# A change to a kernel

A Trainium2 kernel in raw Bass. Each change is traced through the code before it is run; then its result is given, and at the end why.

## The inputs

From the reference program:

~~~python
kernel_name = 'mk_adaln_ffn_d2_seqx_r8_5cb313'
~~~

The reference program's inputs, by name, type and shape:

~~~text
x: float32 [8, 128, 512]
itok_B_2_6: int32 [8]
condB_coeff: float32 [8]
mask_Bx4096x4096_ik1: int32 [8, 512, 512]
L0_cond_W_gate: float32 [1376, 512]
L0_cond_W_up: float32 [1376, 512]
L0_cond_W_down: float32 [512, 1376]
L0_cond_A_gate: float32 [1, 16, 16, 512]
L0_cond_B_gate: float32 [1, 16, 1376, 16]
L0_cond_A_up: float32 [1, 16, 16, 512]
L0_cond_B_up: float32 [1, 16, 1376, 16]
L0_cond_A_down: float32 [1, 16, 16, 1376]
L0_cond_B_down: float32 [1, 16, 512, 16]
L0_ffn_lora_A: float32 [8, 16, 512]
L0_ffn_lora_B: float32 [8, 512, 16]
L0_ffn_W: float32 [512, 512]
L0_ffn_bias: float32 [512]
L0_ffn_lora_weights: float32 [8]
L1_cond_W: float32 [512, 512]
L1_cond_b: float32 [512]
L1_ffn_A: float32 [64, 16, 512]
L1_ffn_B: float32 [64, 512, 16]
L1_ffn_Wr: float32 [64, 512]
~~~

## The kernel

This version passes the check below. Parts that the changes do not touch are left out, as marked.

~~~python
from contextlib import ExitStack
import numpy as np
import concourse.bass as bass
from concourse import mybir
F32 = mybir.dt.float32
F32R = mybir.dt.float32r
I32 = mybir.dt.int32
ALU = mybir.AluOpType
ACT = mybir.ActivationFunctionType
AX_X = mybir.AxisListType.X
P = 128
BATCH, SEQ, D = 8, 128, 512
T = BATCH * SEQ
KD = D // P
HALF = T // 2
PAIR = 2 * SEQ
NPAIR = BATCH // 2
F = 1376
FT = -(-F // P)
FPAD = FT * P
F_LAST = F - (FT - 1) * P
RANK = 16
ADAPTERS = 16
LORA_SCALE = 0.5
FFN_SCALE = 2.0
MOE_SCALE = 2.0
EXPERTS = 64
TOPK = 16
JT = EXPERTS * RANK // P
PREP = 5
ADD_AFTER = (2, 3, 5, 6, 9)
WC_RAW = 4
W0_AT = {(0, FT - 1): (0, 1), (1, 3): (2,), (1, 6): (3,)}
LAST_AFTER = (3, 5, 7)
NEG = -3.0e38
WARM_UP = 7
W_FIRST = 6
LAST = FT - 1
FIRST_EVICTED = ((0, 0), (1, 0), (LAST, 0), (LAST, 1), (0, 1), (1, 1))
FIRST_BANK = (4, 0, 2, 4, 6, 0)
AD_LOADS_AFTER = 3
AD_SPLITS_AFTER = (5, 6, 7, 8)
KB = 1024
AM_SLOTS = 4
H_ORDER = [(j + dj, s) for j in range(0, JT, AM_SLOTS) for s in range(2) for dj in range(AM_SLOTS)]
HALF_TAIL = len(H_ORDER) - AM_SLOTS
def build(nc, x_t, small_in, mask_w, w_gu, w_dn, a_gu, a_dn, b_three, b_gu, b_dn,
          lora_a, lora_b, w0_t, w1_t, bias1, wr_t, a_moe, b_moe, consts, out):
    with ExitStack() as ctx:
        base = -(-nc.sbuf_base // 32) * 32
        def sem(name):
            return ctx.enter_context(nc.semaphore(name))
        def at(name, shape, dtype, offset):
            return nc.alloc_sbuf_tensor_at(name, shape, dtype, offset=base + offset)
        R_CONST = 0
        R_X = R_CONST + 11 * KB // 4
        R_U = R_X + 32 * KB
        R_T = R_U + 40 * KB
        R_S = R_T + 8 * KB
        R_AD = R_S + 4 * KB
        R_ACT = R_AD + 32 * KB
        assert base + R_ACT + 88 * KB <= nc.sbuf_usable_end
        const_sb = at("const_sb", [P, 464], F32, R_CONST)
        block_mask = const_sb[:, 0:PAIR]
        ident = const_sb[:, PAIR:PAIR + P]
        ident2 = const_sb[:, PAIR + P:PAIR + P + EXPERTS]
        bias0_sb = const_sb[:, 448:448 + KD]
        lora_w_sb = const_sb[:, 448 + KD:448 + KD + 1]
        coeff_sb = const_sb[:, 448 + KD + 1:448 + KD + 1 + BATCH]
        small = R_CONST + 464 * 4
        small_sb = at("small_sb", [P, 64], I32, small)
        itok_own = small_sb[:, 0:NPAIR]
        itok_all = small_sb[:, NPAIR:NPAIR + BATCH]
        row_sb = small_sb[:, NPAIR + BATCH:NPAIR + BATCH + FT * NPAIR].rearrange("q (f p) -> q f p", p=NPAIR)
# ... lines 75 to 81 left out
        def slots(name, shape, dtype, offset):
            return [at(f"{name}{u}", shape, dtype, R_U + 20 * KB * (1 - u) + offset) for u in range(2)]
        x_hl = at("x_hl", [P, 2, KD, T], F32R, R_X)
        w_hl = slots("w_hl", [P, 2, KD, 2, P], F32R, 0)
        w_raw = slots("w_raw", [P, KD, 2, P], F32, 8 * KB)
        b_raw = slots("b_raw", [P, NPAIR, 2, P], F32, 12 * KB)
        b_st = slots("b_st", [P, NPAIR, 2, P], F32R, 16 * KB)
        t_st = at("t_st", [P, NPAIR, 2, PAIR], F32R, R_T)
        glu = at("glu", [P, 2, HALF], F32, R_S)
        act = at("act", [P, FT * 2 * T], F32R, R_ACT)
        st = R_ACT + 40 * KB
        x_raw = at("x_raw", [P, KD, T], F32, st)
        a_raw = at("a_raw", [P, BATCH, KD, 2, RANK], F32, st + 16 * KB)
        b_first = at("b_first", [P, NPAIR, 3, 2, P], F32, st + 20 * KB)
        t_raw = at("t_raw", [P, NPAIR, 2, PAIR], F32, st + 32 * KB)
        warm = at("warm", [P, P + 1], F32, R_S)
        w_last = at("w_last", [P, NPAIR, 2, KD, 2, P], F32R, R_AD)
# ... lines 99 to 105 left out
        last_hl = [at(f"last_hl{p}", [P, 2, D], F32R, place) for p, place in enumerate(
            (R_X + 24 * KB, R_X + 28 * KB, R_T, R_X + 16 * KB))]
        td_raw = at("td_raw", [P, NPAIR, PAIR], F32, R_S)
        d_hl = at("d_hl", [P, 2, KD, T], F32R, R_U)
        la_hl = at("la_hl", [P, 2, D], F32R, R_U + 20 * KB)
# ... lines 111 to 115 left out
        x2 = at("x2", [P, KD, T], F32, R_ACT + 56 * KB)
# ... lines 117 to 137 left out
        hg = [at(f"hg{n}", [P, 2, 2, T], F32R, place) for n, place in enumerate(
            (R_X + 16 * KB, R_ACT, R_ACT + 16 * KB, R_ACT + 32 * KB))]
        bm_raw = at("bm_raw", [P, 2, JT, P], F32, R_U + 32 * KB)
        bm_hl = at("bm_hl", [P, 2, 2, JT, P], F32R, R_AD + 16 * KB)
        ps = ctx.enter_context(nc.psum_tensor("ps", [P, 8, 512], F32))
# ... lines 143 to 186 left out
        gate_tr, late_banks_free = sem("gate_tr"), sem("late_banks_free")
        am_hi, am_lo, h_ready, hg_mul, hg_hi, hg_lo = (sem("am_hi"), sem("am_lo"), sem("h_ready"), sem("hg_mul"),
                                                      sem("hg_hi"), sem("hg_lo"))
        bm_hi, bm_lo, o_ready = sem("bm_hi"), sem("bm_lo"), sem("o_ready")
        def last_act(h, g):
            at0 = (FT - 1) * 2 * T + h * T + g * HALF
            return act[F_LAST:P, at0:at0 + HALF].rearrange("q (p n) -> q p n", p=2)
        def ranks(b):
            return slice(RANK * (b % 2), RANK * (b % 2) + RANK)
        def a_part(h, g, par):
            both = w_last[:, 2 * g:2 * g + 2, h].rearrange("q p k m f -> q p (k m) f")
            return both[:, :, :, F_LAST + RANK * par:F_LAST + RANK * par + RANK]
        def a_own(g, par):
            own = a_raw[:].rearrange("q (p two) k m r -> q p two (k m) r", two=2)
            return own[:, 2 * g:2 * g + 2, par]
        def w_last_own(p, h):
            return w_last[:, p, h, :, :, 0:F_LAST]
        def first_rows(n):
            return slice(0, F_LAST if FIRST_EVICTED[n][0] == LAST else P)
        def evicted(f, s):
            return FIRST_EVICTED.index((f, s)) if (f, s) in FIRST_EVICTED else 2 * f + 2 + s
        block = ctx.enter_context(nc.Block())
        @block.sync
        def _(sp):
            def load_x0(k):
                sp.dma_start(x_raw[:, k, 0:HALF], x_t[:, k, 0:HALF]).then_inc(dma_x0[k], 16)
            for h in range(2):
                sp.dma_start(x_raw[:, 0, h * PAIR:h * PAIR + PAIR],
                             x_t[:, 0, h * PAIR:h * PAIR + PAIR]).then_inc(dma_x0_pair[h], 16)
            sp.dma_start(w_raw[1][:, 0], w_gu[1, :, 0]).then_inc(dma_w_first[1][0], 16)
            load_x0(1)
# ... lines 218 to 224 left out
            def load_a(b, done):
                adapter = sp.value_load(itok_all[0:1, b:b + 1], min_val=0, max_val=ADAPTERS - 1)
                sp.dma_start(a_raw[:, b].rearrange("q k m r -> q (k m r)"),
                             a_gu[bass.ds(adapter, 1)]).then_inc(done, 16)
            for b in range(2):
                load_a(b, dma_a[0])
            for k in range(KD):
                sp.dma_start(x_raw[:, k, HALF:T], x_t[:, k, HALF:T]).then_inc(dma_x1[k], 16)
            sp.dma_start(const_sb[F_LAST:P, 0:PAIR], consts[F_LAST:P, 0:PAIR]).then_inc(dma_own, 16)
            for b in range(4, 6):
                load_a(b, dma_a[1])
            sp.dma_start(const_sb[:, PAIR:464], consts[:, PAIR:464]).then_inc(dma_const, 16)
            def load_tile(f, slot):
                sp.wait_ge(dma_b_first[1], 32)
                for made in (w_hi, w_lo):
                    sp.wait_ge(made, W_FIRST + f - 3)
                sp.dma_start(w_raw[slot][:], w_gu[bass.ds(f, 1)]).then_inc(dma_w[slot], 16)
# ... lines 242 to 253 left out
            def load_wd(f):
                sp.wait_ge(wd_hi, f - 1)
                sp.wait_ge(wd_lo, f - 1)
                sp.dma_start(wd_raw[:, f % 2], w_dn[f]).then_inc(dma_wd[f % 2], 16)
            def load_mask(b):
                if b >= WC_RAW:
                    sp.wait_ge(wc_lo, b - WC_RAW + 1)
                    sp.wait_ge(wc_hi, b - WC_RAW + 1)
                elif b == 3:
                    sp.wait_ge(w0_lo, KD)
                    sp.wait_ge(w0_hi, KD)
                sp.dma_start(wc_raw[b % WC_RAW][:].bitcast(I32), mask_w[b]).then_inc(dma_mask[b % WC_RAW], 16)
# ... lines 266 to 283 left out
            for s in range(2):
                half = slice(s * HALF, s * HALF + HALF)
                sp.dma_start(x2[:, :, half], x_t[:, :, half]).then_inc(dma_x2[s], 16)
            load_mask(6)
            load_mask(7)
            def load_am(j):
                if j >= 2:
                    sp.wait_ge(am_hi, j - 1)
                    sp.wait_ge(am_lo, j - 1)
                sp.dma_start(am_raw[:, j % 2], a_moe[j]).then_inc(dma_am[j % 2], 16)
            sp.wait_ge(wc_hi, 5)
            sp.wait_ge(wc_lo, 5)
            for j in range(4):
                load_am(j)
            sp.wait_ge(wc_hi, BATCH)
            sp.wait_ge(wc_lo, BATCH)
            for o in range(2):
                sp.dma_start(bm_raw[:, o], b_moe[o]).then_inc(dma_bm[o], 16)
            for j in range(4, JT):
                load_am(j)
            for o in range(2, KD):
                sp.wait_ge(bm_hi, o - 1)
                sp.wait_ge(bm_lo, o - 1)
                sp.dma_start(bm_raw[:, o % 2], b_moe[o]).then_inc(dma_bm[o % 2], 16)
            for n in range(2 * KD - 1):
                o, s = n // 2, n % 2
                sp.wait_ge(late_banks_free, 4 + n + 1)
                half = slice(s * HALF, s * HALF + HALF)
                sp.dma_start(out[o, :, half], x2[:, o, half]).then_inc(dma_out, 16)
            sp.wait_ge(late_banks_free, 4 + 2 * KD + 1)
            sp.dma_start(out[KD - 1, :, T - PAIR:T], x2[:, KD - 1, T - PAIR:T]).then_inc(dma_out, 16)
            sp.wait_ge(dma_out, 16 * 2 * KD)
            sp.wait_ge(dma_out_pair, 16)
        @block.gpsimd
        def _(pool):
            def load_a(g):
                for b in (4 * g + 2, 4 * g + 3):
                    adapter = pool.value_load(itok_all[0:1, b:b + 1], min_val=0, max_val=ADAPTERS - 1)
                    pool.dma_start(a_raw[:, b].rearrange("q k m r -> q (k m r)"),
                                   a_gu[bass.ds(adapter, 1)]).then_inc(dma_a_pool[g], 16)
            pool.wait_ge(dma_small, 16)
            load_a(0)
            nc.gpsimd.tensor_scalar(itok_first[:], itok_own, RANK, None, ALU.mult).then_inc(row_step, 1)
            pool.wait_ge(row_step, 1)
            nc.gpsimd.tensor_tensor(row_of[:], row_sb, itok_first[:].unsqueeze(1).broadcast_to([P, FT, NPAIR]),
                                    ALU.add).then_inc(row_step, 1)
            pool.wait_ge(row_step, 2)
            def load_b_first(g):
                for p in (2 * g, 2 * g + 1):
                    nc.gpsimd.indirect_dma_start(
                        b_first[0:F_LAST, p].rearrange("q u m f -> q (u m f)"), None, b_three,
                        bass.IndirectOffsetOnAxis(ap=row_of[0:F_LAST, 0, p:p + 1], axis=0)).then_inc(dma_b_first[g], 16)
            def load_b(f):
                for p in range(NPAIR):
                    nc.gpsimd.indirect_dma_start(
                        b_raw[f % 2][0:F_LAST, p].rearrange("q m f -> q (m f)"), None, b_gu,
                        bass.IndirectOffsetOnAxis(ap=row_of[0:F_LAST, f - 2, p:p + 1], axis=0)).then_inc(dma_b[f % 2], 16)
            def load_ad():
                for b in range(BATCH):
                    adapter = pool.value_load(itok_all[0:1, b:b + 1], min_val=0, max_val=ADAPTERS - 1)
                    pool.dma_start(ad_raw[:, b].rearrange("q f r -> q (f r)"),
                                   a_dn[bass.ds(adapter, 1)]).then_inc(dma_ad, 16)
            def split_ad(b):
                own = ad_st[:, :, b // 4, :, RANK * (b % 4):RANK * (b % 4) + RANK]
                nc.gpsimd.tensor_copy(own[:, :, 0], ad_raw[:, b]).then_inc(ad_hi, 1)
                pool.wait_ge(ad_hi, b + 1)
                nc.gpsimd.tensor_tensor(own[:, :, 1], ad_raw[:, b], own[:, :, 0].bitcast(F32),
                                        ALU.subtract).then_inc(ad_lo, 1)
# ... lines 352 to 375 left out
            def am_low(j):
                pool.wait_ge(am_hi, j + 1)
                nc.gpsimd.tensor_tensor(am_hl[:, j % AM_SLOTS, 1], am_raw[:, j % 2], am_hl[:, j % AM_SLOTS, 0].bitcast(F32),
                                        ALU.subtract).then_inc(am_lo, 1)
            def bm_low(o):
                pool.wait_ge(bm_hi, o + 1)
                nc.gpsimd.tensor_tensor(bm_hl[:, o % 2, 1], bm_raw[:, o % 2], bm_hl[:, o % 2, 0].bitcast(F32),
                                        ALU.subtract).then_inc(bm_lo, 1)
# ... lines 384 to 388 left out
        def _(act_e):
            def copy(out, in_):
                return nc.scalar.activation(out, in_, ACT.Copy)
            def x_high(k, s):
                if s == 0:
                    act_e.wait_ge(dma_x0[k], 16)
                else:
                    act_e.wait_ge(dma_x1[k], 16)
                half = slice(s * HALF, s * HALF + HALF)
                copy(x_hl[:, 0, k, half], x_raw[:, k, half]).then_inc(x_hi, 1)
            def w_high(f, slot, use):
                act_e.wait_ge(dma_w[slot], 16 * (use - 1))
                if isinstance(f, int) and f == 2:
                    act_e.wait_ge(w0_used, 1)
                else:
                    act_e.wait_ge(up_ready, 2 * f)
                copy(w_hl[slot][:, 0], w_raw[slot][:]).then_inc(w_hi, 1)
            def b_first_high(g):
                act_e.wait_ge(dma_b_first[g], 32)
                two = slice(2 * g, 2 * g + 2)
                for u, stack in enumerate((b_other, b_st[1], b_st[0])):
                    copy(stack[0:F_LAST, two], b_first[0:F_LAST, two, u]).then_inc(bf_hi, 1)
            def b_high(f, slot, use):
                act_e.wait_ge(dma_b[slot], 16 * NPAIR * (use - 1))
                if isinstance(f, int) and f == 2:
                    act_e.wait_ge(up_ready, evicted(LAST, 1) + 1)
                copy(b_st[slot][0:F_LAST], b_raw[slot][0:F_LAST]).then_inc(b_hi, 1)
            def silu(n, slot, bank, rows=slice(0, P)):
                act_e.wait_ge(gate_ready, n + 1)
                nc.scalar.activation(glu[rows, slot], ps[rows, bank], ACT.Silu).then_inc(silu_done, 1)
            def act_high(n, slot, f, s, rows=slice(0, P)):
                act_e.wait_ge(glu_done, n + 1)
                copy(act[rows, bass.ds(f * (2 * T) + s * HALF, HALF)], glu[rows, slot]).then_inc(act_hi, 1)
            def first_silu(n):
                if n >= 2:
                    act_e.wait_ge(act_lo, n - 1)
                silu(n, n % 2, FIRST_BANK[n], first_rows(n))
            def first_act_high(n):
                f, s = FIRST_EVICTED[n]
                act_high(n, n % 2, f, s, first_rows(n))
            def evacuate(f, u):
                for s in range(2):
                    act_e.wait_ge(act_lo, 2 * f + s + 1)
                    silu(2 * f + 2 + s, s, 4 * (1 - u) + 2 * s)
                    act_high(2 * f + 2 + s, s, f, s)
# ... lines 434 to 437 left out
            def w_first_high(u, ks, part):
                act_e.wait_ge(dma_w_first[u][part], 16)
                copy(w_hl[u][:, 0, ks], w_raw[u][:, ks]).then_inc(w_hi, 1)
            for h in range(2):
                pair = slice(h * PAIR, h * PAIR + PAIR)
                act_e.wait_ge(dma_x0_pair[h], 16)
                copy(x_hl[:, 0, 0, pair], x_raw[:, 0, pair]).then_inc(x_hi if h else x_pair_hi, 1)
            act_e.wait_ge(w_hi, 1)
            w_first_high(1, slice(0, 1), 0)
# ... lines 447 to 453 left out
            def w_last_high(p):
                act_e.wait_ge(dma_w_last, 16)
                copy(w_last_own(p, 0), w_last_raw[:, :, :, 0:F_LAST]).then_inc(wl_hi, 1)
            def a_high(g):
                act_e.wait_ge(dma_a[g], 32)
                act_e.wait_ge(dma_a_pool[g], 32)
                for par in range(2):
                    copy(a_part(0, g, par), a_own(g, par)).then_inc(wl_hi, 1)
# ... lines 462 to 466 left out
            def t_high(g):
                two = slice(2 * g, 2 * g + 2)
                act_e.wait_ge(t_masked, g + 1)
                for rows in (slice(0, 32), slice(64, 96)):
                    copy(t_st[rows, two], t_raw[0:32, two]).then_inc(t_hi, 1)
# ... lines 472 to 506 left out
            def wd_high(f):
                act_e.wait_ge(dma_wd[f % 2], 16 * (f // 2 + 1))
                if f < 2:
                    act_e.wait_ge(up_ready, 2 * FT)
                else:
                    act_e.wait_ge(down_tiles, f - 1)
                copy(wd_hl[:, f % 2, 0], wd_raw[:, f % 2]).then_inc(wd_hi, 1)
            def form(b):
                act_e.wait_ge(dma_mask[b % WC_RAW], 16 * (b // WC_RAW + 1))
                act_e.wait_ge(coeff_done, 2)
                wc = wc_raw[b % WC_RAW]
                nc.scalar.activation(wc[:], wc[:].bitcast(I32), ACT.Identity, bias=coeff_neg[:, b:b + 1],
                                     scale=coeff2[:, b:b + 1]).then_inc(wc_formed, 1)
            def wc_high(b):
                act_e.wait_ge(wc_added, b + 1)
                if b < 3:
                    act_e.wait_ge(down_tiles, 2 * b + 2)
                elif b == 3:
                    act_e.wait_ge(d_ready, 2 * KD)
                elif b == 4:
                    act_e.wait_ge(x2_ready, 2 * KD)
                else:
                    act_e.wait_ge(c_ready, b - PREP + 1)
                copy(wc_hl[b % PREP][:, 0], wc_raw[b % WC_RAW][:]).then_inc(wc_hi, 1)
            def xs_high(b):
                act_e.wait_ge(x2_done, KD if b < BATCH // 2 else 2 * KD)
                if b >= 2:
                    act_e.wait_ge(c_ready, b - 1)
                copy(xs_hl[:, b % 2, 0], x2[:, :, b * SEQ:b * SEQ + SEQ]).then_inc(xs_hi, 1)
            def ct_high(b):
                act_e.wait_ge(ct_ready, b + 1)
                copy(c_hl[:, 0, :, b * SEQ:b * SEQ + SEQ],
                     ps[:, 2 + b % 2].rearrange("p (o t) -> p o t", t=SEQ)).then_inc(ct_hi, 1)
            def am_high(j):
                act_e.wait_ge(dma_am[j % 2], 16 * (j // 2 + 1))
                if j < AM_SLOTS:
                    act_e.wait_ge(c_ready, 5)
                else:
                    act_e.wait_ge(h_ready, H_ORDER.index((j - AM_SLOTS, 1)) + 1)
                copy(am_hl[:, j % AM_SLOTS, 0], am_raw[:, j % 2]).then_inc(am_hi, 1)
            def s_copy(s):
                act_e.wait_ge(s_ready, s + 1)
                copy(s_sb[:], ps[:, 4]).then_inc(s_copied, 1)
            def exponent(s):
                act_e.wait_ge(shifted, s + 1)
                nc.scalar.activation(expo[:], expo[:], ACT.Exp).then_inc(exp_done, 1)
            def gate_copy(s):
                act_e.wait_ge(gate_tr, s + 1)
                copy(gate_x[:, s], ps[:, 6]).then_inc(late_banks_free, 2)
            wd_high(0)
            def w0_high(k):
                act_e.wait_ge(w0_sum, k + 1)
                copy(w0_hl[:, 0, k], w0_raw[:, k]).then_inc(w0_hi, 1)
            def td_copy(g):
                act_e.wait_ge(td_ready, g + 1)
                for h in range(2):
                    done = copy(td_raw[F_LAST:P, 2 * g + h], ps[32 * h:32 * h + 32, 4 + g, h * PAIR:h * PAIR + PAIR])
                done.then_inc(td_copied, 1)
            def td_high(g):
                act_e.wait_ge(td_masked, g + 1)
                copy(last_act(0, g), td_raw[F_LAST:P, 2 * g:2 * g + 2]).then_inc(td_hi, 1)
            def last_high(p):
                if p == 0:
                    act_e.wait_ge(dma_last, 16 * NPAIR)
                    act_e.wait_ge(dma_bd, 16 * NPAIR)
                if p == NPAIR - 1:
                    act_e.wait_ge(down_tiles, FT - 2)
                copy(last_hl[p][:, 0], last_raw[:, p]).then_inc(last_hi, 1)
# ... lines 575 to 593 left out
            for s in range(2):
                for o in range(KD):
                    act_e.wait_ge(d_ready, KD * s + o + 1)
                    copy(d_hl[:, 0, o, s * HALF:s * HALF + HALF], ps[:, 4 * s + o]).then_inc(d_hi, 1)
            act_e.wait_ge(dma_l1, 32)
            copy(wr_st[:, :, 0], wr_raw[:]).then_inc(wr_hi, 1)
# ... lines 600 to 617 left out
            ct_high(BATCH - 1)
            exponent(0)
            am_high(2)
            am_high(3)
            def hg_high(n):
                j, s = H_ORDER[n]
                act_e.wait_ge(hg_mul, n + 1)
                copy(hg[j // 2][:, j % 2, 0, s * HALF:s * HALF + HALF], hg_raw[:, n % 2]).then_inc(hg_hi, 1)
            def bm_high(o):
                act_e.wait_ge(dma_bm[o % 2], 16 * (o // 2 + 1))
                if o >= 2:
                    act_e.wait_ge(o_ready, 2 * o - 2)
                copy(bm_hl[:, o % 2, 0], bm_raw[:, o % 2]).then_inc(bm_hi, 1)
            s_copy(1)
            gate_copy(0)
            exponent(1)
            for n in range(4):
                hg_high(n)
            gate_copy(1)
            for n in range(4, 2 * JT):
                if 4 <= n < 8:
                    am_high(n)
                hg_high(n)
                if n in (8, 10):
                    bm_high((n - 8) // 2)
            for o in range(2, KD):
                bm_high(o)
            act_e.wait_ge(late_banks_free, 4 + 2 * KD)
            act_e.dma_start(out[KD - 1, :, HALF:T - PAIR], x2[:, KD - 1, HALF:T - PAIR]).then_inc(dma_out_pair, 16)
        @block.vector
        def _(dve):
            def low(out, whole, high):
                return nc.vector.tensor_tensor(out, whole, high.bitcast(F32), ALU.subtract)
            def x_low(k, s):
                n = KD * s + k
                dve.wait_ge(x_hi, n + 1)
                half = slice(s * HALF, s * HALF + HALF)
                low(x_hl[:, 1, k, half], x_raw[:, k, half], x_hl[:, 0, k, half]).then_inc(x_lo, 1)
            def w_low(f, slot):
                dve.wait_ge(w_hi, W_FIRST + f - 1)
                low(w_hl[slot][:, 1], w_raw[slot][:], w_hl[slot][:, 0]).then_inc(w_lo, 1)
            def b_low(f, slot):
                dve.wait_ge(b_hi, f - 1)
                rows = slice(64, 96)
                low(b_st[slot][rows], b_raw[slot][rows], b_st[slot][rows]).then_inc(b_lo, 1)
            def gate(n, slot, bank, rows=slice(0, P)):
                dve.wait_ge(silu_done, n + 1)
                dve.wait_ge(up_ready, n + 1)
                nc.vector.tensor_tensor(glu[rows, slot], glu[rows, slot], ps[rows, bank],
                                        ALU.mult).then_inc(glu_done, 1)
            def act_low(n, slot, f, s, rows=slice(0, P)):
                dve.wait_ge(act_hi, n + 1)
                low(act[rows, bass.ds(f * (2 * T) + T + s * HALF, HALF)], glu[rows, slot],
                    act[rows, bass.ds(f * (2 * T) + s * HALF, HALF)]).then_inc(act_lo, 1)
            def first_gate(n):
                gate(n, n % 2, FIRST_BANK[n] + 1, first_rows(n))
            def first_act_low(n):
                f, s = FIRST_EVICTED[n]
                act_low(n, n % 2, f, s, first_rows(n))
            def evacuate(f, u):
                for s in range(2):
                    gate(2 * f + 2 + s, s, 4 * (1 - u) + 2 * s + 1)
                    act_low(2 * f + 2 + s, s, f, s)
            nc.vector.memset(warm[:], 0.0).then_inc(warm_set, 1)
            def w_first_low(u, ks, n):
                dve.wait_ge(w_hi, n)
                low(w_hl[u][:, 1, ks], w_raw[u][:, ks], w_hl[u][:, 0, ks]).then_inc(w_lo, 1)
            dve.wait_ge(dma_w_first[0][0], 16)
            nc.vector.tensor_copy(w_hl[0][:, 0, 0:1], w_raw[0][:, 0:1]).then_inc(w_hi, 1)
            for h in range(2):
                pair = slice(h * PAIR, h * PAIR + PAIR)
                dve.wait_ge(x_hi if h else x_pair_hi, 1)
                low(x_hl[:, 1, 0, pair], x_raw[:, 0, pair], x_hl[:, 0, 0, pair]).then_inc(x_lo if h else x_pair_lo, 1)
                w_first_low(h, slice(0, 1), h + 1)
            x_low(1, 0)
# ... lines 693 to 698 left out
            def w_last_low(p, n):
                dve.wait_ge(wl_hi, n)
                low(w_last_own(p, 1), w_last_raw[:, :, :, 0:F_LAST], w_last_own(p, 0)).then_inc(wl_lo, 1)
            def a_low(g, n):
                for par in range(2):
                    dve.wait_ge(wl_hi, n + par)
                    low(a_part(1, g, par), a_own(g, par), a_part(0, g, par)).then_inc(wl_lo, 1)
# ... lines 706 to 710 left out
            def b_first_low(g):
                two, rows = slice(2 * g, 2 * g + 2), slice(64, 96)
                for u, stack in enumerate((b_other, b_st[1], b_st[0])):
                    dve.wait_ge(bf_hi, 3 * g + u + 1)
                    low(stack[rows, two], b_first[rows, two, u], stack[rows, two]).then_inc(bf_lo, 1)
# ... lines 716 to 718 left out
            def t_mask(g):
                dve.wait_ge(t_ready, g + 1)
                bank = FIRST_BANK[2 + g]
                own = block_mask[F_LAST:P].unsqueeze(1).broadcast_to([P - F_LAST, 2, PAIR])
                for m in range(2):
                    done = nc.vector.tensor_tensor(t_raw[0:32, 2 * g:2 * g + 2, m],
                                                   ps[F_LAST:P, bank + m].rearrange("q (p n) -> q p n", p=2),
                                                   own, ALU.mult)
                done.then_inc(t_masked, 1)
            def t_low(g):
                two = slice(2 * g, 2 * g + 2)
                dve.wait_ge(t_hi, 2 * g + 1)
                low(t_st[32:64, two], t_raw[0:32, two], t_st[0:32, two]).then_inc(t_lo, 1)
# ... lines 732 to 767 left out
            low(lb_hl[:, 1], lb_raw[:], lb_hl[:, 0]).then_inc(lora_lo, 1)
            nc.vector.tensor_scalar(coeff2[:], coeff_sb, 2.0, None, ALU.mult).then_inc(coeff_done, 1)
            nc.vector.tensor_scalar(coeff_neg[:], coeff_sb, -1.0, None, ALU.mult).then_inc(coeff_done, 1)
            evacuate(FT - 2, 1)
            def wd_low(f):
                dve.wait_ge(wd_hi, f + 1)
                low(wd_hl[:, f % 2, 1], wd_raw[:, f % 2], wd_hl[:, f % 2, 0]).then_inc(wd_lo, 1)
            dve.wait_ge(act_lo, 2 * FT)
            dve.wait_ge(dma_ffn_w, 16)
            def w0_add(k):
                dve.wait_ge(w0_ready, k + 1)
                nc.vector.tensor_tensor(w0_raw[:, k], w0_raw[:, k], ps[:, k % 2], ALU.add).then_inc(w0_sum, 1)
            def td_add(g):
                dve.wait_ge(td_copied, g + 1)
                for h in range(2):
                    own = td_raw[F_LAST:P, 2 * g + h]
                    done = nc.vector.tensor_tensor(own, own, ps[64 + 32 * h:96 + 32 * h, 4 + g, h * PAIR:h * PAIR + PAIR],
                                                   ALU.add)
                done.then_inc(td_summed, 1)
            def td_mask(g):
                dve.wait_ge(td_summed, g + 1)
                two = td_raw[F_LAST:P, 2 * g:2 * g + 2]
                own = block_mask[F_LAST:P].unsqueeze(1).broadcast_to([P - F_LAST, 2, PAIR])
                nc.vector.tensor_tensor(two, two, own, ALU.mult).then_inc(td_masked, 1)
            def td_low(g):
                dve.wait_ge(td_hi, g + 1)
                low(last_act(1, g), td_raw[F_LAST:P, 2 * g:2 * g + 2], last_act(0, g)).then_inc(td_lo, 1)
            def w0_low(k):
                dve.wait_ge(w0_hi, k + 1)
                low(w0_hl[:, 1, k], w0_raw[:, k], w0_hl[:, 0, k]).then_inc(w0_lo, 1)
            def last_low(p):
                dve.wait_ge(last_hi, p + 1)
                low(last_hl[p][:, 1], last_raw[:, p], last_hl[p][:, 0]).then_inc(last_lo, 1)
# ... lines 801 to 814 left out
            def x2_add(s):
                dve.wait_ge(dma_x2[s], 16)
                for o in range(KD):
                    half = slice(s * HALF, s * HALF + HALF)
                    dve.wait_ge(x2_ready, KD * s + o + 1)
                    nc.vector.scalar_tensor_tensor(x2[:, o, half], ps[:, 4 * s + o], bias0_sb[:, o:o + 1],
                                                   x2[:, o, half], ALU.add, ALU.add).then_inc(x2_done, 1)
            def wc_add(b):
                dve.wait_ge(wc_formed, b + 1)
                if b == 0:
                    dve.wait_ge(dma_cond_w, 16)
                wc = wc_raw[b % WC_RAW]
                nc.vector.tensor_tensor(wc[:], wc[:], w1_raw[:], ALU.add).then_inc(wc_added, 1)
            def wc_low(b):
                dve.wait_ge(wc_hi, b + 1)
                low(wc_hl[b % PREP][:, 1], wc_raw[b % WC_RAW][:], wc_hl[b % PREP][:, 0]).then_inc(wc_lo, 1)
            def wc_low_half(b, n):
                ks = slice(2 * n, 2 * n + 2)
                if n == 0:
                    dve.wait_ge(wc_hi, b + 1)
                done = low(wc_hl[b % PREP][:, 1, ks], wc_raw[b % WC_RAW][:, ks], wc_hl[b % PREP][:, 0, ks])
                if n == 1:
                    done.then_inc(wc_lo, 1)
            def xs_low(b):
                dve.wait_ge(xs_hi, b + 1)
                low(xs_hl[:, b % 2, 1], x2[:, :, b * SEQ:b * SEQ + SEQ], xs_hl[:, b % 2, 0]).then_inc(xs_lo, 1)
            def c_bias(b):
                dve.wait_ge(c_ready, b + 1)
                if b >= 2:
                    dve.wait_ge(ct_ready, b - 1)
                nc.vector.tensor_tensor(c_tok[:, b % 2], ps[:, b % 2], bias1_sb[:], ALU.add).then_inc(c_done, 1)
            def ct_low(b):
                dve.wait_ge(ct_hi, b + 1)
                cols = slice(b * SEQ, b * SEQ + SEQ)
                low(c_hl[:, 1, :, cols], ps[:, 2 + b % 2].rearrange("p (o t) -> p o t", t=SEQ),
                    c_hl[:, 0, :, cols]).then_inc(ct_lo, 1)
            steps = [0]
            def step(ins):
                steps[0] += 1
                ins.then_inc(top_step, 1)
                dve.wait_ge(top_step, steps[0])
            def route_first8(s):
                dve.wait_ge(score_ready, s + 1)
                step(nc.vector.tensor_copy(score[:], ps[:, 5, 0:4 * EXPERTS].rearrange("p (t e) -> p t e", t=4)))
                for t in range(4):
                    last = nc.vector.max(top8[:, t, 0], score[:, t])
                step(last)
                nc.vector.tensor_tensor(expo[:], score[:], top8[:, :, 0, 0:1].broadcast_to([P, 4, EXPERTS]),
                                        ALU.subtract).then_inc(shifted, 1)
                for t in range(4):
                    last = nc.vector.match_replace(left1[:, t], top8[:, t, 0], score[:, t], NEG)
                step(last)
            def route_next8():
                for t in range(4):
                    last = nc.vector.max(top8[:, t, 1], left1[:, t])
                step(last)
                for t in range(4):
                    last = nc.vector.match_replace(left2[:, t], top8[:, t, 1], left1[:, t], NEG)
                step(last)
                step(nc.vector.tensor_tensor(left2[:], left2[:], score[:], ALU.not_equal))
            def route_gates(s):
                dve.wait_ge(exp_done, s + 1)
                step(nc.vector.tensor_tensor(left1[:], expo[:], left2[:], ALU.mult))
                step(nc.vector.tensor_reduce(gate_sum[:], left1[:], AX_X, ALU.add))
                step(nc.vector.reciprocal(gate_inv[:], gate_sum[:]))
                if s:
                    dve.wait_ge(gate_tr, s)
                for t in range(4):
                    last = nc.vector.tensor_scalar(
                        gate2[:, t], left1[:, t].unsqueeze(1).broadcast_to([P, 2, EXPERTS]),
                        gate_inv[:, t:t + 1], MOE_SCALE, ALU.mult, ALU.mult)
                last.then_inc(gate_done, 1)
# ... lines 887 to 896 left out
            for s in range(2):
                for o in range(KD):
                    half = slice(s * HALF, s * HALF + HALF)
                    dve.wait_ge(d_hi, KD * s + o + 1)
                    low(d_hl[:, 1, o, half], ps[:, 4 * s + o], d_hl[:, 0, o, half]).then_inc(d_lo, 1)
# ... lines 902 to 928 left out
            def hg_gate(n):
                j, s = H_ORDER[n]
                dve.wait_ge(h_ready, n + 1)
                dve.wait_ge(late_banks_free, 2 * (s + 1))
                if n >= 2:
                    dve.wait_ge(hg_hi, n - 1)
                    dve.wait_ge(hg_lo, n - 1)
                nc.vector.tensor_tensor(hg_raw[:, n % 2], ps[:, n % 4], gate_x[:, s],
                                        ALU.mult).then_inc(hg_mul, 1)
            def hg_low(n):
                j, s = H_ORDER[n]
                half = slice(s * HALF, s * HALF + HALF)
                dve.wait_ge(hg_hi, n + 1)
                low(hg[j // 2][:, j % 2, 1, half], hg_raw[:, n % 2], hg[j // 2][:, j % 2, 0, half]).then_inc(hg_lo, 1)
            route_first8(1)
            hg_gate(0)
            hg_gate(1)
            hg_low(0)
            route_next8()
            hg_low(1)
            hg_gate(2)
            route_gates(1)
            hg_low(2)
            hg_gate(3)
            hg_low(3)
            for n in range(4, 2 * JT):
                hg_gate(n)
                if n >= 5:
                    hg_low(n - 1)
            hg_low(2 * JT - 1)
            for n in range(2 * KD - 1):
                o, s = n // 2, n % 2
                half = slice(s * HALF, s * HALF + HALF)
                dve.wait_ge(o_ready, n + 1)
                nc.vector.tensor_tensor(x2[:, o, half], ps[:, 4 + n % 4], x2[:, o, half], ALU.add)\
                    .then_inc(late_banks_free, 1)
            for h in range(2):
                pair = slice(HALF + h * PAIR, HALF + h * PAIR + PAIR)
                dve.wait_ge(o_ready, 2 * KD + h)
                nc.vector.tensor_tensor(x2[:, KD - 1, pair], ps[:, 7 - 3 * h, 0:PAIR], x2[:, KD - 1, pair], ALU.add)\
                    .then_inc(late_banks_free, 1)
        @block.tensor
        def _(pe):
            def mm3(out, w_high, w_low, m_high, m_low, start, stop):
                nc.tensor.matmul(out, w_high, m_high, start=start, stop=False)
                nc.tensor.matmul(out, w_high, m_low, start=False, stop=False)
                return nc.tensor.matmul(out, w_low, m_high, start=False, stop=stop)
            def halves(s):
                return slice(s * HALF, s * HALF + HALF)
            def project(slot, bank, s, first=False, part=range(KD)):
                for k in part:
                    if first:
                        pe.wait_ge(x_hi, KD * s + k + 1)
                        pe.wait_ge(x_lo, KD * s + k + 1)
                    m = bank % 2
                    last = mm3(ps[:, bank], w_hl[slot][:, 0, k, m], w_hl[slot][:, 1, k, m],
                               x_hl[:, 0, k, halves(s)], x_hl[:, 1, k, halves(s)], k == 0, False)
                return last
            def adapt(stack, bank, s, cols=P):
                m = bank % 2
                for h in range(2):
                    last = nc.tensor.matmul(ps[0:cols, bank, h * PAIR:h * PAIR + PAIR],
                                            stack[0:F_LAST, 2 * s + h, m, 0:cols], t_st[0:F_LAST, 2 * s + h, m],
                                            start=False, stop=h == 1, skip_group_check=cols < P)
                last.then_inc(up_ready if m else gate_ready, 1)
            pe.wait_ge(warm_set, 1)
            for _ in range(WARM_UP):
                nc.tensor.matmul(ps[:, 7, 0:P], warm[:, 0:P], warm[:, 0:P], start=True, stop=True)
            def project_first(u, k):
                n = 2 * min(k, 2) + u + 1
                pe.wait_ge(w_hi, n)
                pe.wait_ge(x_hi, k + 1)
                for m in range(2):
                    nc.tensor.matmul(ps[:, FIRST_BANK[u] + m], w_hl[u][:, 0, k, m], x_hl[:, 0, k, halves(0)],
                                     start=k == 0, stop=False)
                pe.wait_ge(x_lo, k + 1)
                for m in range(2):
                    nc.tensor.matmul(ps[:, FIRST_BANK[u] + m], w_hl[u][:, 0, k, m], x_hl[:, 1, k, halves(0)],
                                     start=False, stop=False)
                pe.wait_ge(w_lo, n)
                for m in range(2):
                    nc.tensor.matmul(ps[:, FIRST_BANK[u] + m], w_hl[u][:, 1, k, m], x_hl[:, 0, k, halves(0)],
                                     start=False, stop=False)
            def project_last(s):
                bank = FIRST_BANK[2 + s]
                pe.wait_ge(wl_hi, 4 * s + 4)
                pe.wait_ge(wl_lo, 4 * s + 4)
                for m in range(2):
                    if s == 1:
                        pe.wait_ge(glu_done if m else silu_done, 1)
                    for p in (2 * s, 2 * s + 1):
                        cols = slice(p * PAIR, p * PAIR + PAIR)
                        for k in range(KD):
                            last = mm3(ps[:, bank + m, PAIR * (p % 2):PAIR * (p % 2) + PAIR],
                                       w_last[:, p, 0, k, m], w_last[:, p, 1, k, m],
                                       x_hl[:, 0, k, cols], x_hl[:, 1, k, cols],
                                       k == 0 and p % 2 == 0, k == KD - 1 and p % 2 == 1)
                last.then_inc(t_ready, 1)
            def adapt_first(n):
                f, s = FIRST_EVICTED[n]
                for m in range(2):
                    if f == LAST:
                        adapt(b_st[0], FIRST_BANK[n] + m, s, F_LAST)
                    else:
                        adapt(b_st[1] if f else b_other, FIRST_BANK[n] + m, s)
            def project_pair(h):
                pair = slice(h * PAIR, h * PAIR + PAIR)
                def pass_of(part_w, part_x):
                    for m in range(2):
                        nc.tensor.matmul(ps[:, FIRST_BANK[0] + m, pair], w_hl[0][:, part_w, 0, m], x_hl[:, part_x, 0, pair],
                                         start=h == part_w == part_x == 0, stop=False)
# ... lines 1040 to 1073 left out
            def tile(f, u):
                bank = 4 * (1 - u)
                for s in range(2):
                    pe.wait_ge(silu_done, 2 * f + s)
                    project(u, bank + 2 * s, s)
                    pe.wait_ge(glu_done, 2 * f + s)
                    project(u, bank + 2 * s + 1, s)
                pe.wait_ge(b_hi, f - 1)
                pe.wait_ge(b_lo, f - 1)
                for s in range(2):
                    for m in range(2):
                        adapt(b_st[u], bank + 2 * s + m, s)
# ... lines 1086 to 1091 left out
            def act_part(f, h, lo, n):
                at0 = f * 2 * T + h * T + lo
                return act[:, at0:at0 + n]
# ... lines 1095 to 1098 left out
            for g in range(2):
                for n, f in enumerate(by_eviction):
# ... lines 1101 to 1109 left out
                    for k in W0_AT.get((g, n), ()):
# ... lines 1111 to 1117 left out
                        mm3(ps[:, k % 2], la_hl[:, 0, cols], la_hl[:, 1, cols], lb_hl[:, 0], lb_hl[:, 1], True,
                            True).then_inc(w0_ready, 1)
            pe.wait_ge(glu_done, 2 * FT)
            for f in range(FT - 1):
# ... lines 1122 to 1169 left out
            def turn(b):
                pe.wait_ge(c_done, b + 1)
                if b >= 2:
                    pe.wait_ge(ct_lo, b - 1)
                for o in range(KD):
                    last = nc.tensor.transpose(ps[:, 2 + b % 2, o * SEQ:o * SEQ + SEQ],
                                               c_tok[:, b % 2, o * P:o * P + P], ident)
                last.then_inc(ct_ready, 1)
            def scores(s):
                pe.wait_ge(ct_hi, 4 * s + 4)
                pe.wait_ge(ct_lo, 4 * s + 4)
                pe.wait_ge(x2_done, 2 * KD)
                pe.wait_ge(wr_hi, 1)
                pe.wait_ge(wr_lo, 1)
                for k in range(KD):
                    for h in range(2):
                        last = nc.tensor.matmul(ps[:, 4], wr_st[:, k].rearrange("p h e -> p (h e)"),
                                                c_hl[:, h, k, halves(s)], start=(k == 0 and h == 0),
                                                stop=(k == KD - 1 and h == 1))
                last.then_inc(s_ready, 1)
            def turn_scores(s):
                pe.wait_ge(s_copied, s + 1)
                for t in range(4):
                    last = nc.tensor.matmul(ps[:, 5, t * EXPERTS:(t + 1) * EXPERTS], s_sb[:, t * P:t * P + P],
                                            ident2, start=True, stop=True)
                last.then_inc(score_ready, 1)
            def turn_gates(s):
                pe.wait_ge(gate_done, s + 1)
                if s:
                    pe.wait_ge(late_banks_free, 2)
                for t in range(4):
                    last = nc.tensor.transpose(ps[:, 6, t * P:t * P + P],
                                               gate2[:, t].rearrange("p c e -> p (c e)"), ident)
                last.then_inc(gate_tr, 1)
            def experts(n, part=range(KD)):
                j, s = H_ORDER[n]
                pe.wait_ge(am_hi, j + 1)
                pe.wait_ge(am_lo, j + 1)
                if n >= 4:
                    pe.wait_ge(hg_mul, n - 3)
                for k in part:
                    last = mm3(ps[:, n % 4], am_hl[:, j % AM_SLOTS, 0, k], am_hl[:, j % AM_SLOTS, 1, k],
                               c_hl[:, 0, k, halves(s)], c_hl[:, 1, k, halves(s)], k == 0, k == KD - 1)
                    if k == KD - 1:
                        last.then_inc(h_ready, 1)
            cond(0)
            for b in range(1, BATCH):
                cond(b)
                if b == 5:
                    scores(0)
                turn(b - 1)
                if b == 6:
                    turn_scores(0)
            pe.wait_ge(c_done, BATCH - 1)
            experts(0, range(1))
            turn(BATCH - 1)
            experts(0, range(1, KD))
            scores(1)
            experts(1)
            turn_scores(1)
            turn_gates(0)
            pe.wait_ge(ct_lo, BATCH)
            experts(2)
            experts(3)
            experts(4)
            experts(5)
            turn_gates(1)
            for n in range(6, 2 * JT):
                experts(n)
            def combine(o, u, s, bank, cols):
                for j in range(JT):
                    last = mm3(bank, bm_hl[:, u, 0, j], bm_hl[:, u, 1, j],
                               hg[j // 2][:, j % 2, 0, cols], hg[j // 2][:, j % 2, 1, cols], j == 0, j == JT - 1)
                last.then_inc(o_ready, 1)
            for o in range(KD):
                u = o % 2
                pe.wait_ge(bm_hi, o + 1)
                pe.wait_ge(bm_lo, o + 1)
                for s in range(2):
                    pe.wait_ge(late_banks_free, 2 * o + s + 1)
                    pe.wait_ge(hg_lo, HALF_TAIL + AM_SLOTS * s)
                    if 2 * o + s < 2 * KD - 1:
                        combine(o, u, s, ps[:, 4 + 2 * u + s], halves(s))
            for h in range(2):
                if h == 1:
                    pe.wait_ge(late_banks_free, 4 + 5)
                combine(KD - 1, 1, 1, ps[:, 7 - 3 * h, 0:PAIR], slice(HALF + h * PAIR, HALF + h * PAIR + PAIR))
def constants():
    row, col = np.arange(P)[:, None], np.arange(PAIR)[None, :]
    own = (row % 32) // RANK == col // SEQ
    eye = np.eye(P)
    return np.concatenate([LORA_SCALE * own, eye, eye[:, :EXPERTS] + eye[:, EXPERTS:]], 1).astype(np.float32)
def rows_of_tiles():
    row = np.arange(P)[:, None, None] % RANK
    tile = ADAPTERS * RANK * np.arange(FT)[None, :, None]
    return np.broadcast_to(row + tile, (P, FT, NPAIR)).astype(np.int32)
def columns(width, parts):
    filled = sum(v.shape[1] for v in parts)
    return np.concatenate(parts + [np.zeros((P, width - filled), parts[0].dtype)], 1)
def features_first(w, tiles):
    return w.T.reshape(tiles, P, -1).transpose(1, 0, 2)
def kernel(x, itok_B_2_6, condB_coeff, mask_Bx4096x4096_ik1, L0_cond_W_gate, L0_cond_W_up, L0_cond_W_down,
           L0_cond_A_gate, L0_cond_B_gate, L0_cond_A_up, L0_cond_B_up, L0_cond_A_down, L0_cond_B_down,
           L0_ffn_lora_A, L0_ffn_lora_B, L0_ffn_W, L0_ffn_bias, L0_ffn_lora_weights, L1_cond_W, L1_cond_b,
           L1_ffn_A, L1_ffn_B, L1_ffn_Wr):
    import concourse.bacc as bacc
    from concourse.bass_utils import run_bass_kernel_spmd
    def pad_f(w, axis):
        widths = [(0, 0)] * w.ndim
        widths[axis] = (0, FPAD - F)
        return np.pad(w, widths)
    a = {k: np.asarray(v) for k, v in locals().items() if isinstance(v, np.ndarray) or hasattr(v, "dtype")}
    w_gu = np.stack([pad_f(a["L0_cond_W_gate"], 0), pad_f(a["L0_cond_W_up"], 0)])
    w_gu = w_gu.reshape(2, FT, P, KD, P).transpose(1, 4, 3, 0, 2)
# ... lines 1284 to 1288 left out
    ins = {
        "x_t": features_first(a["x"].reshape(T, D), KD),
        "small_in": columns(64, [np.tile(np.repeat(itok.reshape(NPAIR, 2).T, RANK, axis=0), (4, 1)),
# ... lines 1292 to 1309 left out
        "wr_t": features_first(a["L1_ffn_Wr"], KD),
        "a_moe": a["L1_ffn_A"].transpose(1, 0, 2).reshape(JT, P, KD, P).transpose(0, 3, 2, 1),
        "b_moe": a["L1_ffn_B"].transpose(2, 0, 1).reshape(JT, P, KD, P).transpose(2, 1, 0, 3),
        "consts": columns(464, [constants(), a["L0_ffn_bias"].reshape(KD, P).T,
                                np.repeat(a["L0_ffn_lora_weights"], RANK).reshape(P, 1),
                                np.broadcast_to(a["condB_coeff"].reshape(1, BATCH), (P, BATCH))]),
    }
    ins = {k: np.ascontiguousarray(v) for k, v in ins.items()}
    nc = bacc.Bacc("TRN2", target_bir_lowering=False, num_devices=1)
    args = [nc.dram_tensor(k, v.shape, mybir.dt.from_np(v.dtype), kind="ExternalInput").ap() for k, v in ins.items()]
    out = nc.dram_tensor("out", (KD, P, T), F32, kind="ExternalOutput").ap()
# ... lines 1321 to 1324 left out
~~~

## The check

Each version is built for the chip and then run in the instruction-level simulator with its race detector on. The run must end, and the outputs must be finite and agree with the reference within bounds. A version can fail by a data race, a semaphore race, a deadlock, NaN or inf, wrong values, a read of memory that it has not written, or a refusal by the build. The simulator fills memory that was never written with NaN and refuses most reads of bytes that still belong to an earlier tile.

## Change 1, to the kernel above

~~~diff
--- before.py
+++ after.py
@@ -44,6 +44,7 @@
 AM_SLOTS = 4
 H_ORDER = [(j + dj, s) for j in range(0, JT, AM_SLOTS) for s in range(2) for dj in range(AM_SLOTS)]
 HALF_TAIL = len(H_ORDER) - AM_SLOTS
+LAST_TILES = (JT - 2, JT - 1)
 def build(nc, x_t, small_in, mask_w, w_gu, w_dn, a_gu, a_dn, b_three, b_gu, b_dn,
           lora_a, lora_b, w0_t, w1_t, bias1, wr_t, a_moe, b_moe, consts, out):
     with ExitStack() as ctx:
@@ -310,7 +311,7 @@
                 sp.wait_ge(late_banks_free, 4 + n + 1)
                 half = slice(s * HALF, s * HALF + HALF)
                 sp.dma_start(out[o, :, half], x2[:, o, half]).then_inc(dma_out, 16)
-            sp.wait_ge(late_banks_free, 4 + 2 * KD + 1)
+            sp.wait_ge(late_banks_free, 4 + 2 * KD + 2)
             sp.dma_start(out[KD - 1, :, T - PAIR:T], x2[:, KD - 1, T - PAIR:T]).then_inc(dma_out, 16)
             sp.wait_ge(dma_out, 16 * 2 * KD)
             sp.wait_ge(dma_out_pair, 16)
@@ -642,7 +643,7 @@
                     bm_high((n - 8) // 2)
             for o in range(2, KD):
                 bm_high(o)
-            act_e.wait_ge(late_banks_free, 4 + 2 * KD)
+            act_e.wait_ge(late_banks_free, 4 + 2 * KD + 1)
             act_e.dma_start(out[KD - 1, :, HALF:T - PAIR], x2[:, KD - 1, HALF:T - PAIR]).then_inc(dma_out_pair, 16)
         @block.vector
         def _(dve):
@@ -956,7 +957,7 @@
                 if n >= 5:
                     hg_low(n - 1)
             hg_low(2 * JT - 1)
-            for n in range(2 * KD - 1):
+            for n in range(2 * KD):
                 o, s = n // 2, n % 2
                 half = slice(s * HALF, s * HALF + HALF)
                 dve.wait_ge(o_ready, n + 1)
@@ -964,8 +965,9 @@
                     .then_inc(late_banks_free, 1)
             for h in range(2):
                 pair = slice(HALF + h * PAIR, HALF + h * PAIR + PAIR)
-                dve.wait_ge(o_ready, 2 * KD + h)
-                nc.vector.tensor_tensor(x2[:, KD - 1, pair], ps[:, 7 - 3 * h, 0:PAIR], x2[:, KD - 1, pair], ALU.add)\
+                dve.wait_ge(o_ready, 2 * KD + h + 1)
+                dve.wait_ge(late_banks_free, 4 + 2 * KD)
+                nc.vector.tensor_tensor(x2[:, KD - 1, pair], ps[:, 4 + h, 0:PAIR], x2[:, KD - 1, pair], ALU.add)\
                     .then_inc(late_banks_free, 1)
         @block.tensor
         def _(pe):
@@ -1236,10 +1238,17 @@
             turn_gates(1)
             for n in range(6, 2 * JT):
                 experts(n)
-            def combine(o, u, s, bank, cols):
-                for j in range(JT):
-                    last = mm3(bank, bm_hl[:, u, 0, j], bm_hl[:, u, 1, j],
-                               hg[j // 2][:, j % 2, 0, cols], hg[j // 2][:, j % 2, 1, cols], j == 0, j == JT - 1)
+            def combine(o, u, s, tiles=range(JT)):
+                bank = ps[:, 4 + 2 * u + s]
+                for j in tiles:
+                    last = mm3(bank, bm_hl[:, u, 0, j], bm_hl[:, u, 1, j], hg[j // 2][:, j % 2, 0, halves(s)],
+                               hg[j // 2][:, j % 2, 1, halves(s)], j == 0, j == tiles[-1])
+                return last
+            def combine_pair(h):
+                cols = slice(HALF + h * PAIR, HALF + h * PAIR + PAIR)
+                for j in LAST_TILES:
+                    last = mm3(ps[:, 4 + h, 0:PAIR], bm_hl[:, 1, 0, j], bm_hl[:, 1, 1, j], hg[j // 2][:, j % 2, 0, cols],
+                               hg[j // 2][:, j % 2, 1, cols], j == LAST_TILES[0], j == LAST_TILES[-1])
                 last.then_inc(o_ready, 1)
             for o in range(KD):
                 u = o % 2
@@ -1249,11 +1258,11 @@
                     pe.wait_ge(late_banks_free, 2 * o + s + 1)
                     pe.wait_ge(hg_lo, HALF_TAIL + AM_SLOTS * s)
                     if 2 * o + s < 2 * KD - 1:
-                        combine(o, u, s, ps[:, 4 + 2 * u + s], halves(s))
+                        combine(o, u, s).then_inc(o_ready, 1)
+            combine(KD - 1, 1, 1, range(LAST_TILES[0])).then_inc(o_ready, 1)
             for h in range(2):
-                if h == 1:
-                    pe.wait_ge(late_banks_free, 4 + 5)
-                combine(KD - 1, 1, 1, ps[:, 7 - 3 * h, 0:PAIR], slice(HALF + h * PAIR, HALF + h * PAIR + PAIR))
+                pe.wait_ge(late_banks_free, 4 + 4 + h + 1)
+                combine_pair(h)
 def constants():
     row, col = np.arange(P)[:, None], np.arange(PAIR)[None, :]
     own = (row % 32) // RANK == col // SEQ
~~~

### Trace

1. The hunks in order.
- New constant `LAST_TILES = (JT - 2, JT - 1)`. With JT = 64*16/128 = 8 it is (6, 7).
- SP: the wait before the final store of `out[KD-1, :, T-PAIR:T]` goes from 4+8+1 = 13 to 14 on `late_banks_free`.
- ACT: the wait before its store of columns `HALF:T-PAIR` goes from 12 to 13.
- DVE: the full-half add loop runs n = 0..7 instead of 0..6. It touches PSUM bank 7 and `x2[:, 3, 512:1024]` at n = 7.
- DVE: the pair adds wait `o_ready` 9 and 10 and `late_banks_free` 12. They read banks 4 and 5 (before: 7 and 4).
- PE: `combine` takes `tiles`, derives its bank and returns `last`. `combine_pair(h)` is new and handles tiles 6 and 7 into bank 4+h.
- PE: the loop attaches `then_inc(o_ready, 1)` outside `combine`. The tail becomes a partial combine of tiles 0..5, then two pairs behind waits of 9 and 10.

2. Who increments `late_banks_free`? ACT's `gate_copy(0)` and `gate_copy(1)` add 2 each, giving 4. DVE then adds 1 per full-half add: n = 0 gives 5, n = 3 gives 8, n = 4 gives 9, n = 5 gives 10, n = 6 gives 11, n = 7 gives 12. The pairs give 13 and 14. Could a DVE increment come before ACT's second +2 and blur a value? Before the output adds, `hg_gate` with s = 1 waits `late_banks_free` 2*(1+1) = 4, so both ACT increments have landed before 5 is possible. Every value above 4 has one meaning.

3. `o_ready` counts. The PE loop covers 2*o+s = 0..6 with one increment each, 1..7. The trip o = 3, s = 1 runs only its waits, since 7 < 7 is false. Then `combine(KD - 1, 1, 1, range(LAST_TILES[0])).then_inc(o_ready, 1)` gives 8, and the pairs give 9 and 10. DVE n = 7 waits 8, and the pair waits `2 * KD + h + 1` are 9 and 10. The counts agree. The Trainium skill's TensorE page says MATMULs start and complete in program order, so an increment on the last matmul covers the whole group.

4. Banks in the loop, with `bank = ps[:, 4 + 2 * u + s]`. (0,0) is bank 4, (0,1) 5, (1,0) 6, (1,1) 7, (2,0) 4, (2,1) 5, (3,0) 6. DVE reads `ps[:, 4 + n % 4]`, the same list. The reuse wait is `2 * o + s + 1`: for (2,0) it is 5, the n = 0 add of bank 4; for (3,0) it is 7, the n = 2 add of bank 6.

5. Does the partial combine overwrite bank 7 too early? Its bank is 4+2+1 = 7, whose previous tenant is n = 3, read by the add that gives 8. The wait lives in the loop's last trip: o = 3, s = 1 waits `late_banks_free` 8 although it issues nothing there. The same trip waits `hg_lo` 12+4 = 16, all of `hg`. The partial combine follows directly on that queue, so both waits protect it. `bm_hl` slot 1 for o = 3 is covered by `bm_hi` and `bm_lo` 4.

6. The pair banks. `pe.wait_ge(late_banks_free, 4 + 4 + h + 1)` is 9 for h = 0 and 10 for h = 1. Bank 4 last held n = 4, freed at 9; bank 5 last held n = 5, freed at 10. Could a pair's matmuls meet DVE in one bank, a PSUM collision? While PE writes bank 4, DVE can be on n = 5, 6 or 7, in banks 5, 6 and 7. While PE writes bank 5, DVE can be on n = 6, n = 7 or pair 0, in banks 6, 7 and 4. Pair 1 reads bank 5 only after `o_ready` 10. No bank is shared at any point.

7. Accumulation flags. Partial: `j == 0` starts and `j == tiles[-1]` = 5 stops; for `range(JT)` the last is 7. Pair: start at j = 6, stop at j = 7. The start clears the written-bits of the whole bank, but the groups earlier in banks 4 and 5 are complete and already read, and each pair has its own bank. `mm3` starts only on its first matmul, and its other two accumulate into the same columns. Only columns 0:256 are written and only 0:256 are read.

8. Same-engine hazard on `x2`. The n = 7 add writes `x2[:, 3, 512:1024]`, then the pair adds read and rewrite 512:768 and 768:1024. The Vector page warns that issue order does not make such a read-after-write safe. The added `dve.wait_ge(late_banks_free, 4 + 2 * KD)` is 12, reached exactly by the n = 7 add's completion. Pair 0 itself adds 1, but only after it has passed that wait, and pair 1 touches other columns than pair 0. This closes the dependency.

9. Stores. ACT stores columns 512:768 of row 3 after 13, pair 0's increment. Could 13 come from pair 1? VectorE is strict FIFO and pair 1 follows pair 0, so 13 is pair 0. SP stores 768:1024 after 14, pair 1. Had ACT stayed at 12, it would have read the partial sum, but it was raised. SP's loop still has seven stores, n = 0..6, each waiting 4+n+1; n = 6 stores `x2[:, 3, 0:512]` after 11, and later adds write only from 512 up. `dma_out` reaches 7*16+16 = 128 = 16*2*4, and `dma_out_pair` reaches 16.

10. Progress. PE needs 9 and 10 after issuing groups up to `o_ready` 8. DVE adds n = 4 and n = 5 need only 5 and 6. DVE n = 7 needs 8, issued before either pair wait. The pair adds need 9 and 10, which PE supplies. The other `o_ready` waiter printed is `bm_high` with `2 * o - 2` = 2 and 4, supplied by groups 1..4 as before. There is no cycle.

11. Arithmetic. `x2` gets tiles 0..5 for columns 512:1024, then tiles 6 and 7 for 512:768 from bank 4 and for 768:1024 from bank 5. Both pairs use `bm_hl[:, 1]` (o = 3) and `hg[3][:, j % 2, ., cols]` with `cols` starting at HALF + h*256. Each product is counted once, and one extra fp32 rounding is negligible.

12. Legality. Each DVE add has one PSUM input and one SBUF input, with output in SBUF. A pair output is 256 fp32 columns in one bank, as the earlier pairs were. `halves` is defined in the PE function, and `last` is bound before each return. No buffer is added. The left-out part of `cond` lies before these banks' output phase and is untouched.

13. Weighing. Every shifted threshold matches its producer. The riskiest new access is pair 0's read of `x2` just after the n = 7 add on the same engine, closed by `dve.wait_ge(late_banks_free, 4 + 2 * KD)`; the next is PE's reuse of banks 4 and 5, closed by the waits of 9 and 10. The forecast is a pass.

Verdict before the run: it passes the check (chance of passing: 96 in 100).

### Result

The version passed the check.

## Why change 1 passed

A near version failed with a data race:

~~~text
PsumBankConflict: PSUM bank conflict (core 0): DVE READ(ps) and the earlier PE WRITE(ps) both use PSUM bank 7, partitions 0-31, and nothing orders them: the earlier instruction is PE instruction #1664 and engine DVE is only synchronized with PE instructions through #1661.
Prior Instruction I-3484 :  PE Matmult out=[dt.float32@ps_set+3840:[[4096, 128], [1, 256]]] in=[dt.float32r@hg3_125_set+2816:[[4096, 128], [1, 256]], dt.float32r@bm_hl_127_set+3968:[[4096, 128], [1, 128]]] start_tensor_calc=False stop_tensor_calc=True tile_size=(128, 128) tile_position=(0, 0)  update:S[o_ready]++1
[cut]
~~~

From that version to this one (the hunks that bear on the fault; 4 others are left out):

~~~diff
--- before.py
+++ after.py
@@ -965,6 +966,7 @@
             for h in range(2):
                 pair = slice(HALF + h * PAIR, HALF + h * PAIR + PAIR)
-                dve.wait_ge(o_ready, 2 * KD + h)
-                nc.vector.tensor_tensor(x2[:, KD - 1, pair], ps[:, 7, h * PAIR:h * PAIR + PAIR], x2[:, KD - 1, pair], ALU.add)\
+                dve.wait_ge(o_ready, 2 * KD + h + 1)
+                dve.wait_ge(late_banks_free, 4 + 2 * KD)
+                nc.vector.tensor_tensor(x2[:, KD - 1, pair], ps[:, 4 + h, 0:PAIR], x2[:, KD - 1, pair], ALU.add)\
                     .then_inc(late_banks_free, 1)
         @block.tensor
@@ -1243,12 +1245,10 @@
                                hg[j // 2][:, j % 2, 1, halves(s)], j == 0, j == tiles[-1])
                 return last
-            def combine_pair(o, u, j, h):
+            def combine_pair(h):
                 cols = slice(HALF + h * PAIR, HALF + h * PAIR + PAIR)
-                bank = ps[:, 4 + 2 * u + 1, h * PAIR:h * PAIR + PAIR]
-                whole, rest = hg[j // 2][:, j % 2, 0, cols], hg[j // 2][:, j % 2, 1, cols]
-                nc.tensor.matmul(bank, bm_hl[:, u, 0, j], whole, start=False, stop=False, skip_group_check=True)
-                nc.tensor.matmul(bank, bm_hl[:, u, 0, j], rest, start=False, stop=False, skip_group_check=True)
-                nc.tensor.matmul(bank, bm_hl[:, u, 1, j], whole, start=False, stop=True,
-                                 skip_group_check=True).then_inc(o_ready, 1)
+                for j in LAST_TILES:
+                    last = mm3(ps[:, 4 + h, 0:PAIR], bm_hl[:, 1, 0, j], bm_hl[:, 1, 1, j], hg[j // 2][:, j % 2, 0, cols],
+                               hg[j // 2][:, j % 2, 1, cols], j == LAST_TILES[0], j == LAST_TILES[-1])
+                last.then_inc(o_ready, 1)
             for o in range(KD):
                 u = o % 2
@@ -1260,7 +1260,8 @@
                     if 2 * o + s < 2 * KD - 1:
                         combine(o, u, s).then_inc(o_ready, 1)
-            combine(KD - 1, 1, 1, range(JT - 1))
+            combine(KD - 1, 1, 1, range(LAST_TILES[0])).then_inc(o_ready, 1)
             for h in range(2):
-                combine_pair(KD - 1, 1, JT - 1, h)
+                pe.wait_ge(late_banks_free, 4 + 4 + h + 1)
+                combine_pair(h)
 def constants():
     row, col = np.arange(P)[:, None], np.arange(PAIR)[None, :]
~~~

The weak place is the PSUM bank of the two last pair groups. In the near version both wrote bank 7, pair 0 into columns 0:256 and pair 1 into 256:512, and PE waited for nothing between them. DVE could read pair 0's half while PE wrote pair 1's. The message shows this: the PE write starts at `ps_set+3840`, which is 7*512 + 256, so it is pair 1's. DVE was synchronized only through #1661, while the write is #1664, three matmuls later, the size of one pair's group. The reader is likely DVE's pair 0 add on `ps[:, 7, h * PAIR:h * PAIR + PAIR]`; the message gives only bank 7.

Disjoint columns do not help. The PSUM page's rule is per bank and quadrant, whatever the address.

Here `ps[:, 4 + h, 0:PAIR]` gives each pair its own bank, behind `pe.wait_ge(late_banks_free, 4 + 4 + h + 1)`. The value 9 is DVE's n = 4 add of bank 4, and 10 is its n = 5 add of bank 5. Bank 7 holds only the partial sum, read after `o_ready` 8. The extra add on the same `x2` columns is ordered by `dve.wait_ge(late_banks_free, 4 + 2 * KD)`, the value 12 that the n = 7 add completes. The kernel before the change kept the pairs apart with banks 7 and 4.

The trace in hindsight. The forecast was right. Step 6 decided it: with 9 and 10 as the waits, it listed the banks DVE can be in while PE writes bank 4 or bank 5, and found none shared. That is the very conflict the near version ran into. Steps 2, 3, 8 and 9 recount correctly: `late_banks_free` ends at 14, `o_ready` at 10 and `dma_out` at 128. The pass settles in the simulator the doubts over the `x2` read-after-write and the raised store thresholds; a chip run is not run. Step 12 set aside the left-out part of `cond`, without resting on it.

To carry over. When the last PSUM group is split so that one engine reads a part while TensorE computes the next, check that the parts lie in different banks or at least different quadrants (column ranges of one bank do not separate them), and that each bank's previous reader has a wait in front of the new writes.
